# A change to a kernel

A Trainium2 kernel in raw Bass. Each change is traced through the code before it is run; then its result is given, and at the end why.

## The kernel

This version passes the check below. Parts that the changes do not touch are left out, as marked.

~~~python
from contextlib import ExitStack
import numpy as np
import concourse.bass as bass
from concourse import mybir
FP32 = mybir.dt.float32
FP32R = mybir.dt.float32r
BF16 = mybir.dt.bfloat16
ALU = mybir.AluOpType
ACT = mybir.ActivationFunctionType
AX = mybir.AxisListType
P = 128
BATCH, SEQ, D = 4, 1024, 256
TOKENS = BATCH * SEQ
CHUNK = 512
CHUNKS = TOKENS // CHUNK
TILES = CHUNK // P
KD = D // P
E, N, R, TAPS = 512, 16, 128, 4
KE = E // P
EPS = 1e-5
EXP_LN_SET = "natural_log_exp_and_others"
def need(eng, sem, value):
    if isinstance(value, int) and value <= 0:
        return
    eng.wait_ge(sem, value)
class Chain:
    def __init__(self, eng, sem):
        self.eng, self.sem, self.base, self.k = eng, sem, 0, 0
    def link(self, ins):
        self.k += 1
        ins.then_inc(self.sem, 1)
        self.eng.wait_ge(self.sem, self.base + self.k)
# ... lines 33 to 38 left out
def in_time(ap):
    return ap.rearrange("x (b p h) -> x b h p", b=2, h=2)
PASSES = 2
PE_E = KE // PASSES
UNITS = PASSES * N
ALL_UNITS = CHUNKS * UNITS
def mamba(nc, res, dram):
    U_RING, C_RING, A_RING = 6, 8, 3
    ctx = ExitStack()
    with ctx:
        def sb(name, shape, dt=FP32):
            return ctx.enter_context(nc.sbuf_tensor("m_" + name, shape, dt))
        def sem(name):
            return ctx.enter_context(nc.semaphore("m_" + name))
        def ps(name, shape):
            return ctx.enter_context(nc.psum_tensor("m_" + name, shape, FP32))
        inw = sb("inw", [P, KD, E])
        skw = sb("skw", [P, KD, E])
        wd1 = sb("wd1", [P, KE, R])
        wd2 = sb("wd2", [P, E])
        wbc = sb("wbc", [P, KE, P])
        outw = sb("outw", [P, KE, D])
        normw = sb("normw", [P, KD])
        convw = sb("convw", [P, KE, TAPS])
# ... lines 63 to 68 stand in the diff
        pick = sb("pick", [P, 2 * N], FP32R)
        mhalf = sb("mhalf", [P, 2, TILES])
        nothing = sb("nothing", [P, KE, TAPS - 1])
        pause = sb("pause", [P, 2])
        stats = sb("stats", [P, TILES, 6])
        mv = sb("mv", [P, TILES, 2])
        sc = sb("sc", [P, 7, TILES])
# ... lines 76 to 140 stand in the diff
            b, i = PLACE[name, k]
            eng.wait_ge(full[b], i + 1)
        def wait_freed(eng, name, k):
            b, i = PLACE[name, k]
            eng.wait_ge(free[b], i + 1)
        def free_of(name, k):
            return free[PLACE[name, k][0]]
        def place(M):
            c, i = divmod(M, UNITS)
            return c, c % 2, i // N, i % N
        def pair(p):
            return slice(PE_E * p, PE_E * (p + 1))
        block = ctx.enter_context(nc.Block())
        @block.sync
        def _(sp):
            x_v = dram["x"].rearrange("b (s p h) d -> p (b s) (h d)", p=P, h=2)
            res_v = res[:, :, :].rearrange("p (s h) d -> p s (h d)", h=2)
            sp.dma_start(res_v[:, 0:2, :], x_v[:, 0:2, :]).then_inc(x_first, 16)
            sp.dma_start(normw[:, :], dram["norm_w"]).then_inc(w_in, 16)
            sp.dma_start(inw[:, :, :], dram["in_w"]).then_inc(w_in, 16)
            sp.dma_start(convw[:, :, :], dram["conv_w"]).then_inc(w_conv, 16)
# ... lines 162 to 176 stand in the diff
            def factors(k):
                pool.wait_ge(stats_ready, k + 1)
                need(pool, x_ready, k)
                pool.tensor_scalar(sc[:, 0, :], mv[:, :, 1], EPS, None, ALU.add)
                own.link(pool.tensor_scalar(sc[:, 1, :], mv[:, :, 1], 1.0 + EPS, EPS * EPS, ALU.mult, ALU.add))
                own.link(pool.tensor_tensor(sc[:, 2:4, :], sc[:, 0:2, :], mhalf[:, :, :], ALU.pow))
                pool.tensor_scalar(sc[:, 4, :], sc[:, 2, :], 1.0, None, ALU.add)
                own.link(pool.tensor_tensor(sc[:, 5:7, :], sc[:, 2:4, :],
                                            mv[:, :, 0].unsqueeze(1).to_broadcast([P, 2, TILES]), ALU.mult))
                pool.tensor_scalar(sc[:, 5:7, :], sc[:, 5:7, :], -1.0, None, ALU.mult).then_inc(factors_ready, 1)
            def times_x(k, e):
# ... lines 188 to 198 stand in the diff
            own.link(pool.memset(ident[:, :], 0.0))
            own.link(pool.affine_select(out=ident[:, :], in_=ident[:, :], compare_op=ALU.not_equal, fill=1.0,
                                        base=0, pattern=[[-1, P]], channel_multiplier=1))
            for row in (0, 64):
                own.link(pool.affine_select(out=pick32[:, :], in_=pick32[:, :], compare_op=ALU.not_equal, fill=1.0,
# ... lines 204 to 209 stand in the diff
            for M in range(ALL_UNITS):
                c, q, p, n = place(M)
                u = U[:, M % U_RING, :, :]
                pool.wait_ge(scan_done, PE_E * (M + 1))
# ... lines 214 to 228 stand in the diff
        def _(pe):
            def take(name, k):
                b, i = PLACE[name, k]
                need(pe, free[b], i)
# ... lines 233 to 276 stand in the diff
                    wait_freed(pe, "bc", c)
# ... lines 278 to 327 stand in the diff
            def part(name, k):
                q = k % 2
                if name == "norm":
                    act.wait_ge(factors_ready, k + 1)
                    for j in range(TILES):
                        last = nc.scalar.activation(rn[:, j, :], res[:, TILES * k + j, :], ACT.Identity,
                                                    bias=sc[:, 6, j:j + 1], scale=sc[:, 3, j:j + 1])
                    last.then_inc(rn_ready, 1)
                elif name == "double":
                    act.wait_ge(factors_ready, k + 1)
                    for j in range(TILES):
                        x = res[:, TILES * k + j, :]
                        last = nc.scalar.activation(x, x, ACT.Identity, bias=sc[:, 5, j:j + 1],
                                                    scale=sc[:, 4, j:j + 1])
                    last.then_inc(x_ready, 1)
                elif name[:4] == "turn":
                    d = int(name[4])
                    if d == 1:
                        edge = nothing[:, :, :]
# ... lines 347 to 367 stand in the diff
                    nc.scalar.activation(rT[:, :], bank(name, k), ACT.Copy).then_inc(free_of(name, k), 1)
# ... lines 369 to 390 stand in the diff
                c, q, p, n = place(s // PE_E)
                e = PE_E * p + s % PE_E
                if n == 0:
                    wait_freed(act, f"dt{e}", c)
# ... lines 395 to 410 stand in the diff
            nc.scalar.preload_act_table_set(EXP_LN_SET)
            act.wait_ge(w_A, 16)
            own.link(nc.scalar.activation(negA[:, :, :], negA[:, :, :], ACT.Exp))
            own.link(nc.scalar.activation(negA[:, :, :], negA[:, :, :], ACT.Copy, scale=-1.0))
            for name in ("low", "bc", "dt0", "dt1", "dt2", "dt3"):
# ... lines 416 to 445 stand in the diff
            def part(name, k):
                q = k % 2
                if name == "stats":
                    need(dve, factors_ready, k)
                    for j in range(TILES):
                        last = nc.vector.bn_stats(stats[:, j, :], res[:, TILES * k + j, :])
                    own.link(last)
# ... lines 453 to 488 stand in the diff
                    x = res[:, :, :].rearrange("p (s h) d -> p s (h d)", h=2)[:, 2 * k + int(name[3]), :]
                    nc.vector.tensor_tensor(x, x, bank(name, k), ALU.add).then_inc(free_of(name, k), 1)
            def mult(M):
                c, q, p, n = place(M)
                if n == 0:
                    dve.wait_ge(dx_ready, KE * c + PE_E * (p + 1))
                dve.wait_ge(B_full, M + 1)
                need(dve, nsum_done, M - U_RING + 1)
                nc.vector.tensor_tensor(U[:, M % U_RING, :, :], dx[:, q, pair(p), :],
                                        psB[:, :].unsqueeze(1).to_broadcast([P, PE_E, CHUNK]),
                                        ALU.mult).then_inc(mult_done, 1)
            def scan(M, j):
                c, q, p, n = place(M)
                s, e = PE_E * M + j, PE_E * p + j
                u = U[:, M % U_RING, j, :]
                if j == 0:
                    dve.wait_ge(mult_done, M + 1)
                    if q == 1 and n == 0:
                        dve.wait_ge(carry_ready, UNITS * (c // 2) + N * (p + 1))
                dve.wait_ge(dA_ready, s + 1)
                nc.vector.tensor_tensor_scan(u, dA[:, s % A_RING, :], u, carry[:, e, n:n + 1] if q else 0.0,
# ... lines 510 to 518 stand in the diff
                part(name, 0)
            mult(0)
            for M in range(ALL_UNITS):
                if M + 1 < ALL_UNITS:
# ... lines 523 to 536 stand in the diff
KM = (HIDDEN + EXPERTS) // P
KH = HIDDEN // P
ROWS = TOP * KEYS
assert ROWS == EXPERTS
UPPER = 2 * HIDDEN + EXPERTS
WEIGHTS = KD * UPPER + KM * D
PIECES = 4
FP32R = mybir.dt.float32r
class Shared:
    def __init__(self, sb):
        self.keyz = sb("keyz", [P, 2, 2, KEYS])
        self.weights = [sb(f"weights_{part}", [P, PIECES, WEIGHTS // PIECES], FP32R) for part in ("hi", "lo")]
        self.wq = sb("wq", [P, KD, P])
        self.ident = sb("ident", [P, P])
# ... lines 551 to 557 left out
        last = nc.vector.bn_stats(stats[:, j, :], res[:, TILES * c + j, :])
# ... lines 559 to 561 left out
        last = nc.vector.bn_aggr(mv4[:, j, :], stats[:, j, :])
    own.link(last)
    return nc.vector.tensor_copy(norms.mv[:, :, :].rearrange("p (c j) v -> p c j v", j=TILES)[:, c, :, :], mv4[:, :, :])
def ffn(nc, res, dram, name, shared, norms, first, out=None):
    ctx = ExitStack()
    with ctx:
        def sb(what, shape, dt=FP32):
            return ctx.enter_context(nc.sbuf_tensor(f"{name}_{what}", shape, dt))
        z = [sb("z_hi", [P, KD, CHUNK], FP32R), sb("z_lo", [P, KD, CHUNK], FP32R)]
        QT = sb("QT", [P, CHUNKS, CHUNK])
        ffn_queries(nc, res, dram, name + "q", shared, norms, first, z, QT)
        ffn_layers(nc, res, name + "l", shared, norms, first, z, QT, out)
def ffn_queries(nc, res, dram, name, shared, norms, first, z, QT):
    ctx = ExitStack()
    with ctx:
        def sb(what, shape, dt=FP32):
            return ctx.enter_context(nc.sbuf_tensor(f"{name}_{what}", shape, dt))
        def sem(what):
            return ctx.enter_context(nc.semaphore(f"{name}_{what}"))
        def ps(what, shape):
            return ctx.enter_context(nc.psum_tensor(f"{name}_{what}", shape, FP32))
        keyz, weights, wq, ident = shared.keyz, shared.weights, shared.wq, shared.ident
        whole = sb("whole", [P, PIECES, WEIGHTS // PIECES]) if first else None
        mhalf = sb("mhalf", [P, TILES])
        pause = sb("pause", [P, 2])
        stats = sb("stats", [P, TILES, 6])
        mv4 = sb("mv4", [P, TILES, 2])
        zn = sb("zn", [P, 2, TILES, D])
        zT = sb("zT", [P, 2, KD, CHUNK])
        psT, psQ = ps("psT", [P, 2, KD, CHUNK]), ps("psQ", [P, 2, CHUNK])
        w_q, w_keys, w_piece = sem("w_q"), sem("w_keys"), [sem(f"w_piece{i}") for i in range(PIECES)]
        const_ready, keyz_clear = sem("const_ready"), sem("keyz_clear")
        var_ready, inv_ready, zn_ready = sem("var_ready"), sem("inv_ready"), sem("zn_ready")
        turn_full, zT_ready, q_full, QT_ready = sem("turn_full"), sem("zT_ready"), sem("q_full"), sem("QT_ready")
        hi_ready, z_high, z_low = sem("hi_ready"), sem("z_high"), sem("z_low")
        dve_own, pool_own = sem("dve_own"), sem("pool_own")
        def low(eng, i):
            eng.wait_ge(hi_ready, i + 1)
            eng.tensor_tensor(weights[1][:, i, :], whole[:, i, :], weights[0][:, i, :].bitcast(FP32), ALU.subtract)
        block = ctx.enter_context(nc.Block())
        @block.sync
        def _(sp):
            if first:
                sp.dma_start(wq[:, :, :], dram["W_q"]).then_inc(w_q, 16)
                for i in range(PIECES):
                    sp.dma_start(whole[:, i, :], dram["ffn_w"][:, i, :]).then_inc(w_piece[i], 16)
                sp.wait_ge(keyz_clear, 1)
                sp.dma_start(keyz[0:64, :, 0, :], dram["keys"]).then_inc(w_keys, 16)
                sp.dma_start(keyz[64:128, :, 1, :], dram["keys"]).then_inc(w_keys, 16)
                sp.wait_ge(w_keys, 32)
        @block.gpsimd
        def _(pool):
# ... lines 614 to 620 left out
            pool.memset(pause[:, 1:2], 0.0).then_inc(const_ready, 1)
            pool.wait_ge(const_ready, 1)
            for c in range(CHUNKS):
                at = slice(TILES * c, TILES * (c + 1))
                pool.wait_ge(var_ready, c + 1 if first else 1)
                pool.tensor_tensor(norms.inv[:, at, 0], norms.var[:, at], mhalf[:, :], ALU.pow).then_inc(inv_ready, 1)
# ... lines 627 to 629 left out
        def _(pe):
            pe.wait_ge(const_ready, 1)
# ... lines 632 to 644 left out
            if first:
                pe.wait_ge(w_q, 16)
# ... lines 647 to 656 left out
        def _(act):
            def fetch(c, q):
                act.wait_ge(turn_full, c + 1)
                nc.scalar.activation(zT[:, q, :, :], psT[:, q, :, :], ACT.Copy).then_inc(zT_ready, 1)
            def keep_queries(c, q):
                act.wait_ge(q_full, c + 1)
                nc.scalar.activation(in_time(QT[:, c, :]), psQ[:, q, :].rearrange("x (b h p) -> x b h p", b=2, h=2),
                                     ACT.Copy).then_inc(QT_ready, 1)
            def high(i):
                nc.scalar.activation(weights[0][:, i, :], whole[:, i, :], ACT.Copy).then_inc(hi_ready, 1)
            fetch(0, 0)
            nc.scalar.activation(z[0][:, :, :], psT[:, 0, :, :], ACT.Copy).then_inc(z_high, 1)
# ... lines 669 to 673 left out
            for i in range(PIECES):
# ... lines 675 to 677 left out
                if first:
                    act.wait_ge(w_piece[i], 16)
# ... lines 680 to 682 left out
        def _(dve):
            own = Chain(dve, dve_own)
            def statistics(c):
                own.link(token_statistics(nc, own, norms, res, stats, mv4, pause, c))
                per_chunk = norms.var[:, :].rearrange("p (c j) -> p c j", j=TILES)
                nc.vector.tensor_scalar(per_chunk[:, c, :], mv4[:, :, 1], EPS, None, ALU.add).then_inc(var_ready, 1)
# ... lines 689 to 700 left out
            else:
                nc.vector.tensor_scalar(norms.var[:, :], norms.mv[:, :, 1], EPS, None, ALU.add).then_inc(var_ready, 1)
# ... lines 703 to 724 left out
def ffn_layers(nc, res, name, shared, norms, first, z, QT, out):
    ctx = ExitStack()
    with ctx:
        def sb(what, shape, dt=FP32):
            return ctx.enter_context(nc.sbuf_tensor(f"{name}_{what}", shape, dt))
        def sem(what):
            return ctx.enter_context(nc.semaphore(f"{name}_{what}"))
        def ps(what, shape):
            return ctx.enter_context(nc.psum_tensor(f"{name}_{what}", shape, FP32))
        keyz, weights, ident = shared.keyz, shared.weights, shared.ident
        pause = sb("pause", [P, 5])
        stats = sb("stats", [P, TILES, 6])
# ... lines 737 to 746 left out
        W = sb("W", [P, TILES, TOP, KEYS])
# ... lines 748 to 754 left out
        dif_ready, exp_ready, ex_ready, SW_ready, C_ready = (sem(s) for s in ("dif_ready", "exp_ready", "ex_ready",
# ... lines 756 to 765 left out
        if out is not None:
            @block.sync
            def _(sp):
                out_v = out.rearrange("b (s p h) d -> p (b s) (h d)", p=P, h=2)
                res_v = res[:, :, :].rearrange("p (s h) d -> p s (h d)", h=2)
                for c in range(CHUNKS):
                    sp.wait_ge(out_free, 2 * c + 4)
                    sp.dma_start(out_v[:, 2 * c:2 * c + 2, :], res_v[:, 2 * c:2 * c + 2, :]).then_inc(stored, 16)
# ... lines 774 to 787 left out
        def _(pe):
            C = W[:, :, :, :].rearrange("p j a b -> p j (a b)")
# ... lines 790 to 851 left out
        def _(act):
            pairs = QT[:, :, :].rearrange("x (t s) (u w) -> x t (s u) w", t=2, u=2)
# ... lines 854 to 884 left out
        def _(dve):
# ... lines 886 to 901 left out
            def highest(c):
# ... lines 903 to 915 left out
                for t, (at, n) in enumerate(((0, TOP), (TOP, KEYS))):
                    part = ex[:, :, at:at + n].rearrange("p (b h) k -> p b h k", b=2)
# ... lines 918 to 946 left out
            def low(c, i):
# ... lines 948 to 980 left out
SEQ_TILES = SEQ // P
Q_SCALE = 0.25
def attention(nc, res, dram, norms):
    ctx = ExitStack()
    with ctx:
        def sb(what, shape, dt=FP32):
            return ctx.enter_context(nc.sbuf_tensor("a_" + what, shape, dt))
        def sem(what):
            return ctx.enter_context(nc.semaphore("a_" + what))
        def ps(what, shape):
            return ctx.enter_context(nc.psum_tensor("a_" + what, shape, FP32))
        whole = sb("whole", [P, KD, 4 * D])
        w = [sb("w_hi", [P, KD, 4 * D], FP32R), sb("w_lo", [P, KD, 4 * D], FP32R)]
        KV_COLUMNS, Q_COLUMNS, U_COLUMNS = 0, 2 * D, 3 * D
        wo = sb("wo", [P, KD, D])
        ident = sb("ident", [P, P])
# ... lines 997 to 999 left out
        stats = sb("stats", [P, TILES, 6])
# ... lines 1001 to 1014 left out
        ou = ps("ou", [P, TILES, 2 * D])
        w_whole, w_high, w_low, w_o, const_ready = (sem(s) for s in ("w_whole", "w_high", "w_low", "w_o", "const_ready"))
# ... lines 1017 to 1036 left out
        def _(pool):
# ... lines 1038 to 1048 left out
            def inverse_norms(b):
                for h in range(HALVES):
                    pool.wait_ge(ssq_ready, HALVES * b + h + 1)
                    at = slice(TILES * h, TILES * (h + 1))
                    pool.tensor_tensor(rinv[:, at, :], ssq[:, at, :], mhalf[:, :, :], ALU.pow).then_inc(rinv_ready, 1)
            pool.wait_ge(var_ready, 1)
            for n in range(BATCH):
                at = slice(SEQ_TILES * n, SEQ_TILES * (n + 1))
# ... lines 1057 to 1061 left out
        def _(pe):
# ... lines 1063 to 1101 left out
            def queries(first):
                for half in range(HALVES):
                    for g in range(KD):
                        i = KD * half + g
                        pe.wait_ge(ring_free, first + i - 1)
                        at = Q_COLUMNS + g * P
# ... lines 1108 to 1162 left out
        def _(act):
# ... lines 1164 to 1173 left out
            def queries(first):
                for half in range(HALVES):
                    for g in range(KD):
                        i = KD * half + g
                        act.wait_ge(ring_full, first + i + 1)
                        nc.scalar.activation(qT[:, g, half * CHUNK:(half + 1) * CHUNK], ring[:, i % 2, :], ACT.Relu,
                                             scale=Q_SCALE).then_inc(ring_free, 1)
# ... lines 1181 to 1293 left out
        def sb(name, shape, dt=FP32):
            return ctx.enter_context(nc.sbuf_tensor(name, shape, dt))
# ... lines 1296 to 1333 left out
    arrays, dram = {}, {}
    for name, w in laid.items():
        arrays["in_" + name] = np.ascontiguousarray(w)
        dram[name] = nc.dram_tensor("in_" + name, w.shape, FP32, kind="ExternalInput").ap()
# ... lines 1338 to 1341 left out
~~~

## The check

Each version is built for the chip and then run in the instruction-level simulator with its race detector on. The run must end, and the outputs must be finite and agree with the reference within bounds. A version can fail by a data race, a semaphore race, a deadlock, NaN or inf, wrong values, a read of memory that it has not written, or a refusal by the build. The simulator fills memory that was never written with NaN and refuses most reads of bytes that still belong to an earlier tile.

## Change 1, to the kernel above

~~~diff
--- before.py
+++ after.py
@@ -63,6 +63,8 @@
         convb = sb("convb", [P, KE])
         wd2b = sb("wd2b", [P, KE])
         wskip = sb("wskip", [P, KE])
+        taps = sb("taps", [P, KE, TAPS, P])
+        skip = sb("skip", [P, KE, P])
         negA = sb("negA", [P, KE, N])
         ident = sb("ident", [P, P])
         pick32 = sb("pick32", [P, 2 * N])
@@ -76,65 +78,70 @@
         rn = sb("rn", [P, TILES, D])
         rnT = sb("rnT", [P, KD, CHUNK])
         xin = sb("xin", [P, KE, TAPS - 1 + CHUNK])
-        work = sb("work", [P, KE, CHUNK])
+        work = sb("work", [P, 2, CHUNK])
         rT = sb("rT", [P, CHUNK])
         xs = sb("xs", [P, 2, KE, CHUNK])
-        gate = sb("gate", [P, 2, KE, CHUNK])
+        gate = sb("gate", [P, 2, TILES, E])
+        gated = sb("gated", [P, KE, CHUNK])
         delta = sb("delta", [P, 2, KE, CHUNK])
         dx = sb("dx", [P, 2, KE, CHUNK])
         stack = sb("stack", [P, 2, CHUNK], FP32R)
         U = sb("U", [P, U_RING, PE_E, CHUNK])
         C = sb("C", [P, C_RING, CHUNK])
+        rows = sb("rows", [2 * N, CHUNK])
+        c_rows = nc.dram_tensor("c_rows", (2, N, CHUNK), FP32, kind="Internal").ap()
         carry = sb("carry", [P, KE, N])
-        y = ps("y", [P, PE_E, CHUNK])
-        psB, psC, job = ps("psB", [P, CHUNK]), ps("psC", [P, CHUNK]), ps("job", [P, CHUNK])
+        y = ps("y", [P, TILES, PE_E * P])
+        psB, job = ps("psB", [P, CHUNK]), ps("job", [P, 2, CHUNK])
         dA = ps("dA", [P, A_RING, CHUNK])
         x_first, x_rest = sem("x_first"), sem("x_rest")
-        w_in, w_conv, w_d, w_bc, w_out, w_A = (sem(s) for s in ("w_in", "w_conv", "w_d", "w_bc", "w_out", "w_A"))
+        w_in, w_conv, w_mid, w_out, w_A = (sem(s) for s in ("w_in", "w_conv", "w_mid", "w_out", "w_A"))
         const_ready, pick_ready = sem("const_ready"), sem("pick_ready")
         stats_ready, factors_ready, rn_ready, x_ready = (sem(s) for s in ("stats_ready", "factors_ready", "rn_ready",
                                                                           "x_ready"))
-        conv_in, xs_ready = sem("conv_in"), sem("xs_ready")
+        taps_ready, xs_ready = sem("taps_ready"), sem("xs_ready")
         high_ready, ln_ready, dx_ready = sem("high_ready"), sem("ln_ready"), sem("dx_ready")
-        B_full, C_full, C_ready = sem("B_full"), sem("C_full"), sem("C_ready")
+        B_full, rows_ready, rows_out = sem("B_full"), sem("rows_ready"), sem("rows_out")
+        C_ready = [sem(f"C_ready{i}") for i in range(C_RING)]
         dA_ready, mult_done, scan_done = sem("dA_ready"), sem("mult_done"), sem("scan_done")
         carry_ready, hc_ready, nsum_done = sem("carry_ready"), sem("hc_ready"), sem("nsum_done")
-        gate_ready, gate_done, y_read = sem("gate_ready"), sem("gate_done"), sem("y_read")
+        gate_ready, gate_done = sem("gate_ready"), sem("gate_done")
         dve_own, act_own, pool_own = sem("dve_own"), sem("act_own"), sem("pool_own")
-        banks = [job[:, :], y[:, 0, :], y[:, 1, :]]
-        full = [sem(f"bank{i}_full") for i in range(3)]
-        free = [sem(f"bank{i}_free") for i in range(3)]
-        HEAD_JOBS = ("turn0", "turn1", "in0", "in1", "in2", "in3", "low", "bc", "dt0", "dt1", "dt2", "dt3",
-                     "sk0", "sk1", "sk2", "sk3")
-        PE_AT = {0: "turn0", 1: "turn1", 2: "in0", 4: "in1", 6: "in2", 8: "in3", 10: "out0", 12: "out1",
-                 14: "sk0", 15: "sk1", 16: "sk2", 17: "sk3", 20: "low", 21: "bc", 23: "dt0", 25: "dt1", 27: "dt2",
-                 29: "dt3"}
-        ACT_AT = {0: "turn0", 1: "turn1", 2: "in0", 4: "in1", 6: "in2", 8: "in3", 14: "sk0", 15: "sk1", 16: "sk2",
-                  17: "sk3", 18: "silu", 20: "low", 21: "bc", 22: "norm", 24: "double", 23: "dt0", 25: "dt1",
-                  27: "dt2", 29: "dt3"}
-        DVE_AT = {2: "gated1", 3: "in0", 5: "in1", 7: "in2", 9: "in3", 11: "out0", 13: "out1", 15: "stats",
-                  18: "gated0", 22: "bc", 24: "dt0", 26: "dt1", 28: "dt2", 30: "dt3"}
-        POOL_AT = {3: "gate1", 16: "factors", 19: "gate0", 25: "dx0", 27: "dx1", 29: "dx2", 31: "dx3"}
-        def part_of(at, M):
+        halves = y[:, :, :].rearrange("p (a t) e -> p a (t e)", a=2)
+        banks = [job[:, 0, :], job[:, 1, :], halves[:, 0, :], halves[:, 1, :]]
+        full = [sem(f"bank{i}_full") for i in range(4)]
+        free = [sem(f"bank{i}_free") for i in range(4)]
+        HEAD_JOBS = ("turn0", "turn1", "in0", "in1", "cv0", "in2", "cv1", "in3", "cv2", "cv3", "low", "bc",
+                     "dt0", "dt1", "dt2", "dt3", "sk0", "sk1", "sk2", "sk3")
+        TAIL_JOBS = ("back2", "back3", "out0", "out1")
+        PE_AT = {0: ("turn0", "turn1"), 1: ("in0",), 2: ("cv0",), 3: ("cv0+",), 4: ("in1", "back2"),
+                 5: ("cv1", "back3"), 6: ("cv1+",), 7: ("in2",), 8: ("cv2",), 9: ("cv2+",), 10: ("in3",),
+                 11: ("cv3",), 12: ("cv3+",), 13: ("out0",), 14: ("out0+",), 15: ("low",), 16: ("low+",),
+                 17: ("bc",), 18: ("bc+",), 19: ("dt0",), 20: ("dt1",), 21: ("dt2",), 22: ("dt3",),
+                 23: ("out1",), 24: ("out1+",), 25: ("sk0",), 26: ("sk1",), 27: ("sk2",), 28: ("sk3",),
+                 29: ("back0",), 30: ("back1",)}
+        ACT_AT = {0: ("turn0", "turn1"), 1: ("in0",), 3: ("cv0",), 4: ("in1", "back2"), 5: ("back3",), 6: ("cv1",),
+                  7: ("in2",), 9: ("cv2",), 10: ("in3",), 12: ("cv3",), 13: ("silu",), 16: ("low",), 18: ("bc",),
+                  19: ("dt0",), 20: ("dt1",), 21: ("dt2",), 22: ("dt3",), 23: ("norm",), 24: ("double",),
+                  25: ("sk0",), 26: ("sk1",), 27: ("sk2",), 28: ("sk3",), 29: ("back0",), 30: ("back1",)}
+        DVE_AT = {2: ("gate1",), 14: ("stats",), 15: ("out0",), 18: ("gate0",), 19: ("bc",), 20: ("dt0",),
+                  21: ("dt1",), 22: ("dt2",), 23: ("dt3",), 25: ("out1",)}
+        POOL_AT = {15: ("factors",), 21: ("dx0",), 22: ("dx1",), 23: ("dx2",), 24: ("dx3",)}
+        BEHIND = {"out0": -1, "out0+": -1, "out1": -1, "out1+": -1, "gate1": -1, "back2": -1, "back3": -1,
+                  "gate0": 0, "back0": 0, "back1": 0, "silu": 0, "stats": 2, "factors": 2, "norm": 2, "double": 2}
+        def parts_of(at, M):
             c, i = divmod(M, UNITS)
-            name = at.get(i)
-            if name is None:
-                return None
-            k = c + {"out": -1, "gated1": -1, "gate1": -1, "gated0": 0, "gate0": 0, "stats": 2, "factors": 2,
-                     "norm": 2, "double": 2}.get("out" if name[:3] == "out" else name, 1)
-            return (name, k) if 0 <= k < CHUNKS else None
-        PLACE, taken = {}, [0, 0, 0]
+            chunks = [(name, c + BEHIND.get(name, 1)) for name in at.get(i, ())]
+            return [(name, k) for name, k in chunks if 0 <= k < CHUNKS]
+        PLACE, taken = {}, [0, 0, 0, 0]
         for i, name in enumerate(HEAD_JOBS):
-            PLACE[name, 0] = i % 3, taken[i % 3]
-            taken[i % 3] += 1
+            PLACE[name, 0] = i % 4, taken[i % 4]
+            taken[i % 4] += 1
         HEAD_TAKEN = tuple(taken)
-        for M in range(ALL_UNITS):
-            if part_of(PE_AT, M):
-                PLACE[part_of(PE_AT, M)] = 0, taken[0]
-                taken[0] += 1
-        for i in range(2):
-            PLACE[f"out{i}", CHUNKS - 1] = i, taken[i]
-            taken[i] += 1
+        main = [job for M in range(ALL_UNITS) for job in parts_of(PE_AT, M) if job[0][-1] != "+"]
+        for i, which in enumerate(main + [(name, CHUNKS - 1) for name in TAIL_JOBS]):
+            PLACE[which] = i % 2, taken[i % 2]
+            taken[i % 2] += 1
         def bank(name, k):
             return banks[PLACE[name, k][0]]
         def wait_full(eng, name, k):
@@ -162,15 +169,24 @@
             sp.dma_start(convb[:, :], dram["conv_b"]).then_inc(w_conv, 16)
             sp.dma_start(wd2b[:, :], dram["wd2_b"]).then_inc(w_conv, 16)
             sp.dma_start(wskip[:, :], dram["W_D"]).then_inc(w_conv, 16)
-            sp.dma_start(wd1[:, :, :], dram["wd1"]).then_inc(w_d, 16)
-            sp.dma_start(wd2[:, :], dram["wd2"]).then_inc(w_d, 16)
+            sp.dma_start(wd1[:, :, :], dram["wd1"]).then_inc(w_mid, 16)
+            sp.dma_start(wd2[:, :], dram["wd2"]).then_inc(w_mid, 16)
             for k in range(4):
-                sp.dma_start(wbc[:, :, 32 * k:32 * k + N], dram["wB"]).then_inc(w_bc, 16)
-                sp.dma_start(wbc[:, :, 32 * k + N:32 * k + 2 * N], dram["wC"]).then_inc(w_bc, 16)
+                sp.dma_start(wbc[:, :, 32 * k:32 * k + N], dram["wB"]).then_inc(w_mid, 16)
+                sp.dma_start(wbc[:, :, 32 * k + N:32 * k + 2 * N], dram["wC"]).then_inc(w_mid, 16)
             sp.dma_start(negA[:, :, :], dram["A_log"]).then_inc(w_A, 16)
             sp.dma_start(skw[:, :, :], dram["skip_w"]).then_inc(w_out, 16)
             sp.dma_start(res_v[:, 2:, :], x_v[:, 2:, :]).then_inc(x_rest, 16)
             sp.dma_start(outw[:, :, :], dram["out_w"]).then_inc(w_out, 16)
+            for M in range(ALL_UNITS):
+                c, q, p, n = place(M)
+                if M % UNITS == 0:
+                    sp.wait_ge(rows_ready, c + 1)
+                    sp.dma_start(c_rows[q, :, :], rows[N:, :]).then_inc(rows_out, 16)
+                    sp.wait_ge(rows_out, 16 * (c + 1))
+                need(sp, hc_ready, M - C_RING + 1)
+                sp.dma_start(C[:, M % C_RING, :],
+                             c_rows[q, n:n + 1, :].to_broadcast([P, CHUNK])).then_inc(C_ready[M % C_RING], 16)
         @block.gpsimd
         def _(pool):
             own = Chain(pool, pool_own)
@@ -188,11 +204,6 @@
                 wait_freed(pool, f"dt{e}", k)
                 pool.tensor_tensor(dx[:, k % 2, e, :], delta[:, k % 2, e, :], xs[:, k % 2, e, :],
                                    ALU.mult).then_inc(dx_ready, 1)
-            def gate_mult(k, p):
-                pool.wait_ge(y_read, PASSES * k + p + 1)
-                pool.wait_ge(gate_ready, k + 1)
-                g = gate[:, k % 2, pair(p), :]
-                pool.tensor_tensor(g, g, xs[:, k % 2, pair(p), :], ALU.mult).then_inc(gate_done, 1)
             pool.memset(mhalf[:, :, :], -0.5)
             pool.memset(nothing[:, :, :], 0.0)
             pool.memset(pick32[:, :], 0.0)
@@ -204,6 +215,14 @@
                                             base=-row, pattern=[[-1, 2 * N]], channel_multiplier=1))
             pool.memset(pause[:, 1:2], 0.0).then_inc(const_ready, 1)
             factors(0)
+            pool.wait_ge(w_conv, 64)
+            pool.wait_ge(const_ready, 1)
+            for e in range(KE):
+                last = pool.tensor_tensor(taps[:, e, :, :], ident[:, :].unsqueeze(1).to_broadcast([P, TAPS, P]),
+                                          convw[:, e, :].unsqueeze(2).to_broadcast([P, TAPS, P]), ALU.mult)
+                last.then_inc(taps_ready, 1)
+            pool.tensor_tensor(skip[:, :, :], ident[:, :].unsqueeze(1).to_broadcast([P, KE, P]),
+                               wskip[:, :].unsqueeze(2).to_broadcast([P, KE, P]), ALU.mult).then_inc(taps_ready, 1)
             factors(1)
             for e in range(KE):
                 times_x(0, e)
@@ -214,15 +233,12 @@
                 if q == 0:
                     pool.tensor_copy(carry[:, pair(p), n], u[:, :, CHUNK - 1]).then_inc(carry_ready, 1)
                     pool.wait_ge(carry_ready, UNITS * (c // 2) + N * p + n + 1)
-                pool.wait_ge(C_ready, M + 1)
+                pool.wait_ge(C_ready[M % C_RING], 16 * (M // C_RING + 1))
                 pool.tensor_tensor(u, u, C[:, M % C_RING, :].unsqueeze(1).to_broadcast([P, PE_E, CHUNK]),
                                    ALU.mult).then_inc(hc_ready, 1)
-                if part_of(POOL_AT, M):
-                    name, k = part_of(POOL_AT, M)
+                for name, k in parts_of(POOL_AT, M):
                     if name == "factors":
                         factors(k)
-                    elif name[:4] == "gate":
-                        gate_mult(k, int(name[4]))
                     elif name[:2] == "dx":
                         times_x(k, int(name[2]))
         @block.tensor
@@ -233,44 +249,70 @@
                 return banks[b]
             def done(name, k, last):
                 last.then_inc(full[PLACE[name, k][0]], 1)
-            def mm(out, pairs):
+            def mm(out, pairs, first=True, last=True):
                 for k, (w, x) in enumerate(pairs):
-                    last = nc.tensor.matmul(out, w, x, start=k == 0, stop=k == len(pairs) - 1)
-                return last
-            def part(name, k):
-                q = k % 2
+                    ins = nc.tensor.matmul(out, w, x, start=first and k == 0, stop=last and k == len(pairs) - 1)
+                return ins
+            def part(name, k, whole=False):
+                q, more = k % 2, name[-1] == "+"
+                if more:
+                    name = name[:-1]
+                    out = bank(name, k)
                 if name[:4] == "turn":
                     d = int(name[4])
                     pe.wait_ge(rn_ready, k + 1)
                     out = take(name, k)
                     for j in range(TILES):
                         last = nc.tensor.transpose(out[:, j * P:(j + 1) * P], rn[:, j, d * P:(d + 1) * P], ident[:, :])
-                elif name[:2] in ("in", "sk"):
-                    e, w = int(name[2]) * P, inw if name[:2] == "in" else skw
-                    if name[2] == "0":
+                elif name[:2] == "in":
+                    e = int(name[2]) * P
+                    if e == 0:
                         wait_freed(pe, "turn0", k)
                         wait_freed(pe, "turn1", k)
-                    out = take(name, k)
-                    last = mm(out, [(w[:, d, e:e + P], rnT[:, d, :]) for d in range(KD)])
-                elif name == "low":
-                    pe.wait_ge(xs_ready, k + 1)
-                    last = mm(take(name, k), [(wd1[:, e, :], xs[:, q, e, :]) for e in range(KE)])
-                elif name == "bc":
-                    last = mm(take(name, k), [(wbc[:, e, :], xs[:, q, e, :]) for e in range(KE)])
+                    last = mm(take(name, k), [(inw[:, d, e:e + P], rnT[:, d, :]) for d in range(KD)])
+                elif name[:2] == "sk":
+                    t = int(name[2]) * P
+                    last = mm(take(name, k), [(rnT[:, d, t:t + P], skw[:, d, :]) for d in range(KD)])
+                elif name[:2] == "cv":
+                    e = int(name[2])
+                    if not more:
+                        pe.wait_ge(taps_ready, e + 1)
+                        wait_freed(pe, f"in{e}", k)
+                        out = take(name, k)
+                    last = mm(out, [(taps[:, e, t, :], xin[:, e, t:t + CHUNK])
+                                    for t in (range(TAPS) if whole else (2, 3) if more else (0, 1))],
+                              not more, more or whole)
+                elif name in ("low", "bc"):
+                    w = wd1 if name == "low" else wbc
+                    if not more:
+                        pe.wait_ge(xs_ready, k + 1)
+                        out = take(name, k)
+                    last = mm(out, [(w[:, e, :], xs[:, q, e, :])
+                                    for e in (range(KE) if whole else (2, 3) if more else (0, 1))],
+                              not more, more or whole)
                 elif name[:2] == "dt":
                     e = int(name[2]) * P
                     if e == 0:
                         wait_freed(pe, "low", k)
                     last = mm(take(name, k), [(wd2[:, e:e + P], rT[:, :])])
+                elif name[:4] == "back":
+                    e = int(name[4])
+                    pe.wait_ge(gate_done, PASSES * k + e // PE_E + 1)
+                    out = take(name, k)
+                    for t in range(TILES):
+                        last = nc.tensor.transpose(out[:, t * P:(t + 1) * P], gate[:, q, t, e * P:(e + 1) * P],
+                                                   ident[:, :])
                 elif name[:3] == "out":
                     i = int(name[3])
-                    pe.wait_ge(gate_done, PASSES * (k + 1))
-                    out = take(name, k)
-                    for h in range(2):
-                        for e in range(KE):
-                            last = nc.tensor.matmul(out[:, h * D:(h + 1) * D], in_time(gate[:, q, e, :])[:, i, h, :],
-                                                    outw[:, e, :], start=e == 0, stop=e == KE - 1)
-                done(name, k, last)
+                    if not more:
+                        if i == 0:
+                            wait_freed(pe, "back3", k)
+                        out = take(name, k)
+                    for h in (range(2) if whole else (1,) if more else (0,)):
+                        last = mm(out[:, h * D:(h + 1) * D], [(in_time(gated[:, e, :])[:, i, h, :], outw[:, e, :])
+                                                              for e in range(KE)])
+                if more or whole or name[:2] not in ("cv", "lo", "bc", "ou"):
+                    last.then_inc(full[PLACE[name, k][0]], 1)
             def spread_B(M):
                 c, q, p, n = place(M)
                 if M % UNITS == 0:
@@ -278,50 +320,47 @@
                 need(pe, mult_done, M)
                 nc.tensor.matmul(psB[:, :], pick[:, n:n + 1].to_broadcast([P, P]), stack[:, q, :], start=True,
                                  stop=True).then_inc(B_full, 1)
-            def spread_C(M):
-                c, q, p, n = place(M)
-                if M % UNITS == 0:
-                    wait_freed(pe, "bc", c)
-                need(pe, C_ready, M)
-                nc.tensor.matmul(psC[:, :], pick[:, N + n:N + n + 1].to_broadcast([P, P]), stack[:, q, :], start=True,
-                                 stop=True).then_inc(C_full, 1)
             def nsum(M):
                 c, q, p, n = place(M)
                 if n == 0:
-                    need(pe, y_read, M // N)
+                    need(pe, gate_done, M // N)
+                    for t in range(TILES):
+                        for j in range(PE_E):
+                            e = PE_E * p + j
+                            nc.tensor.matmul(y[:, t, j * P:(j + 1) * P], xs[:, q, e, t * P:(t + 1) * P], skip[:, e, :],
+                                             start=t % 2 == 0 and j == 0, stop=False, skip_group_check=True)
                 pe.wait_ge(hc_ready, M + 1)
-                for e in range(PE_E):
-                    last = nc.tensor.matmul(y[:, e, :], ident[:, :], U[:, M % U_RING, e, :], start=n == 0,
-                                            stop=n == N - 1)
+                for t in range(TILES):
+                    for j in range(PE_E):
+                        last = nc.tensor.matmul(y[:, t, j * P:(j + 1) * P], U[:, M % U_RING, j, t * P:(t + 1) * P],
+                                                ident[:, :], start=False, stop=n == N - 1, is_transpose=True,
+                                                skip_group_check=True)
                 last.then_inc(nsum_done, 1)
             pe.wait_ge(const_ready, 1)
             pe.wait_ge(w_in, 32)
             for name in HEAD_JOBS:
                 if name == "low":
-                    pe.wait_ge(w_d, 32)
-                    pe.wait_ge(w_bc, 128)
+                    pe.wait_ge(w_mid, 160)
                 if name == "sk0":
                     pe.wait_ge(pick_ready, 1)
                     spread_B(0)
-                    spread_C(0)
                     pe.wait_ge(w_out, 32)
-                part(name, 0)
-            spread_C(1)
+                part(name, 0, True)
             spread_B(1)
-            for b in (1, 2):
+            pe.wait_ge(taps_ready, KE + 1)
+            for b in (2, 3):
                 pe.wait_ge(free[b], HEAD_TAKEN[b])
             for M in range(ALL_UNITS):
                 if M + 2 < ALL_UNITS:
                     spread_B(M + 2)
-                    spread_C(M + 2)
-                if part_of(PE_AT, M):
-                    part(*part_of(PE_AT, M))
+                for name, k in parts_of(PE_AT, M):
+                    part(name, k)
                 if M >= 2:
                     nsum(M - 2)
             nsum(ALL_UNITS - 2)
             nsum(ALL_UNITS - 1)
-            part("out0", CHUNKS - 1)
-            part("out1", CHUNKS - 1)
+            for name in TAIL_JOBS:
+                part(name, CHUNKS - 1, True)
         @block.scalar
         def _(act):
             own = Chain(act, act_own)
@@ -347,21 +386,28 @@
                         if q:
                             edge = xin[:, :, CHUNK:]
                         if k > 0:
-                            wait_freed(act, "in3", k - 1)
+                            wait_full(act, "cv3", k - 1)
                         nc.scalar.activation(xin[:, :, 0:TAPS - 1], edge, ACT.Copy)
                     wait_full(act, name, k)
                     nc.scalar.activation(in_time(rnT[:, d, :]),
                                          bank(name, k).rearrange("x (b h p) -> x b h p", b=2, h=2), ACT.Copy,
                                          scale=normw[:, d:d + 1]).then_inc(free_of(name, k), 1)
                 elif name[:2] == "in":
-                    e, ps = int(name[2]), bank(name, k)
                     wait_full(act, name, k)
-                    nc.scalar.activation(xin[:, e, TAPS - 1:], ps, ACT.Copy)
-                    nc.scalar.activation(ps, ps, ACT.Identity, bias=convb[:, e:e + 1],
-                                         scale=convw[:, e, TAPS - 1:TAPS]).then_inc(conv_in, 1)
+                    nc.scalar.activation(xin[:, int(name[2]), TAPS - 1:], bank(name, k),
+                                         ACT.Copy).then_inc(free_of(name, k), 1)
+                elif name[:2] == "cv":
+                    e = int(name[2])
+                    wait_full(act, name, k)
+                    nc.scalar.activation(xs[:, q, e, :], bank(name, k), ACT.Identity,
+                                         bias=convb[:, e:e + 1]).then_inc(free_of(name, k), 1)
                 elif name[:2] == "sk":
                     wait_full(act, name, k)
                     nc.scalar.activation(gate[:, q, int(name[2]), :], bank(name, k),
+                                         ACT.Copy).then_inc(free_of(name, k), 1)
+                elif name[:4] == "back":
+                    wait_full(act, name, k)
+                    nc.scalar.activation(gated[:, int(name[4]), :], bank(name, k),
                                          ACT.Copy).then_inc(free_of(name, k), 1)
                 elif name == "low":
                     wait_full(act, name, k)
@@ -369,22 +415,27 @@
                 elif name == "bc":
                     wait_full(act, name, k)
                     nc.scalar.activation(stack[:, q, :], bank(name, k), ACT.Copy).then_inc(high_ready, 1)
+                    need(act, rows_out, 16 * k)
+                    nc.scalar.activation(rows[:, :], bank(name, k)[0:2 * N, :], ACT.Copy).then_inc(rows_ready, 1)
                 elif name[:2] == "dt":
                     e, ps = int(name[2]), bank(name, k)
-                    w = work[:, e, :]
+                    w = work[:, e % 2, :]
                     wait_full(act, name, k)
+                    if e >= 2:
+                        wait_freed(act, f"dt{e - 2}", k)
                     last = nc.scalar.activation(w, ps, ACT.Abs, bias=wd2b[:, e:e + 1])
                     nc.scalar.activation(ps, ps, ACT.Relu, bias=wd2b[:, e:e + 1])
                     own.link(last)
                     own.link(nc.scalar.activation(w, w, ACT.Exp, scale=-1.0))
                     nc.scalar.activation(w, w, ACT.Ln, bias=1.0).then_inc(ln_ready, 1)
             def silu_x(k):
-                wait_freed(act, "in3", k)
+                for e in range(KE):
+                    wait_freed(act, f"cv{e}", k)
                 x = xs[:, k % 2, :, :]
                 nc.scalar.activation(x, x, ACT.Silu).then_inc(xs_ready, 1)
             def silu_gate(k):
-                wait_freed(act, "sk2", k)
-                wait_freed(act, "sk3", k)
+                for t in range(TILES):
+                    wait_freed(act, f"sk{t}", k)
                 g = gate[:, k % 2, :, :]
                 nc.scalar.activation(g, g, ACT.Silu).then_inc(gate_ready, 1)
             def decay(s):
@@ -395,16 +446,12 @@
                 need(act, scan_done, s - A_RING + 1)
                 nc.scalar.activation(dA[:, s % A_RING, :], delta[:, q, e, :], ACT.Exp,
                                      scale=negA[:, e, n:n + 1]).then_inc(dA_ready, 1)
-            def keep_C(M):
-                act.wait_ge(C_full, M + 1)
-                need(act, hc_ready, M - C_RING + 1)
-                nc.scalar.activation(C[:, M % C_RING, :], psC[:, :], ACT.Copy).then_inc(C_ready, 1)
             act.wait_ge(const_ready, 1)
             nc.scalar.activation(pick[:, :], pick32[:, :], ACT.Copy).then_inc(pick_ready, 1)
             part("norm", 0)
             act.wait_ge(w_in, 32)
             act.wait_ge(w_conv, 64)
-            for name in ("turn0", "turn1", "in0", "in1", "in2", "in3"):
+            for name in ("turn0", "turn1", "in0", "in1", "cv0", "in2", "cv1", "in3", "cv2", "cv3"):
                 part(name, 0)
             part("double", 0)
             silu_x(0)
@@ -416,30 +463,24 @@
                 part(name, 0)
             for s in range(PE_E):
                 decay(s)
-            keep_C(0)
             for name in ("sk0", "sk1", "sk2", "sk3"):
                 part(name, 0)
-            keep_C(1)
             act.wait_ge(x_rest, 16)
             part("norm", 1)
             part("double", 1)
             for M in range(ALL_UNITS):
                 if M + 1 < ALL_UNITS:
                     decay(PE_E * (M + 1))
-                if M + 2 < ALL_UNITS:
-                    keep_C(M + 2)
-                late = part_of(ACT_AT, M) and part_of(ACT_AT, M)[0] == "silu"
-                if part_of(ACT_AT, M) and not late:
-                    part(*part_of(ACT_AT, M))
                 if M + 1 < ALL_UNITS:
                     decay(PE_E * (M + 1) + 1)
-                if late:
-                    k = part_of(ACT_AT, M)[1]
-                    silu_x(k)
-                    if k == 1:
-                        silu_gate(0)
-                    silu_gate(k)
-                    nc.scalar.preload_act_table_set(EXP_LN_SET)
+                for name, k in parts_of(ACT_AT, M):
+                    if name == "silu":
+                        if k + 1 < CHUNKS:
+                            silu_x(k + 1)
+                        silu_gate(k)
+                        nc.scalar.preload_act_table_set(EXP_LN_SET)
+                    else:
+                        part(name, k)
         @block.vector
         def _(dve):
             own = Chain(dve, dve_own)
@@ -453,36 +494,24 @@
                     for j in range(TILES):
                         last = nc.vector.bn_aggr(mv[:, j, :], stats[:, j, :])
                     last.then_inc(stats_ready, 1)
-                elif name[:2] == "in":
-                    e, ps = int(name[2]), bank(name, k)
-                    dve.wait_ge(conv_in, KE * k + e + 1)
-                    if k >= 2:
-                        dve.wait_ge(gate_done, PASSES * (k - 2) + e // PE_E + 1)
-                    for t in range(TAPS - 2):
-                        own.link(nc.vector.scalar_tensor_tensor(ps, xin[:, e, t:t + CHUNK], convw[:, e, t:t + 1], ps,
-                                                                ALU.mult, ALU.add))
-                    t = TAPS - 2
-                    nc.vector.scalar_tensor_tensor(xs[:, q, e, :], xin[:, e, t:t + CHUNK], convw[:, e, t:t + 1], ps,
-                                                   ALU.mult, ALU.add).then_inc(free_of(name, k), 1)
                 elif name == "bc":
                     dve.wait_ge(high_ready, k + 1)
                     low = stack[64:, q, :]
                     last = nc.vector.tensor_tensor(low, bank(name, k)[64:, :], low.bitcast(FP32), ALU.subtract)
                     own.link(last)
+                    dve.wait_ge(rows_ready, k + 1)
                     nc.vector.memset(pause[:, 0:1], 0.0).then_inc(free_of(name, k), 1)
                 elif name[:2] == "dt":
                     e = int(name[2])
                     dve.wait_ge(ln_ready, KE * k + e + 1)
-                    nc.vector.tensor_tensor(delta[:, q, e, :], bank(name, k), work[:, e, :],
+                    nc.vector.tensor_tensor(delta[:, q, e, :], bank(name, k), work[:, e % 2, :],
                                             ALU.add).then_inc(free_of(name, k), 1)
-                elif name[:5] == "gated":
-                    p = int(name[5])
+                elif name[:4] == "gate":
+                    p = int(name[4])
                     dve.wait_ge(nsum_done, UNITS * k + N * (p + 1))
-                    for e in range(PE_E):
-                        x = xs[:, q, PE_E * p + e, :]
-                        last = nc.vector.scalar_tensor_tensor(x, x, wskip[:, PE_E * p + e:PE_E * p + e + 1],
-                                                              y[:, e, :], ALU.mult, ALU.add)
-                    last.then_inc(y_read, 1)
+                    dve.wait_ge(gate_ready, k + 1)
+                    g = gate[:, q, :, PE_E * P * p:PE_E * P * (p + 1)]
+                    nc.vector.tensor_tensor(g, g, y[:, :, :], ALU.mult).then_inc(gate_done, 1)
                 elif name[:3] == "out":
                     wait_full(dve, name, k)
                     dve.wait_ge(x_ready, k + 1)
@@ -510,9 +539,6 @@
                                              ALU.mult, ALU.add).then_inc(scan_done, 1)
             dve.wait_ge(x_first, 16)
             part("stats", 0)
-            dve.wait_ge(w_conv, 64)
-            for name in ("in0", "in1", "in2", "in3"):
-                part(name, 0)
             dve.wait_ge(x_rest, 16)
             part("stats", 1)
             for name in ("bc", "dt0", "dt1", "dt2", "dt3"):
@@ -523,14 +549,9 @@
                     mult(M + 1)
                 for j in range(PE_E):
                     scan(M, j)
-                if part_of(DVE_AT, M):
-                    part(*part_of(DVE_AT, M))
-            part("gated1", CHUNKS - 1)
-            dve.wait_ge(y_read, PASSES * CHUNKS)
-            dve.wait_ge(gate_done, PASSES * CHUNKS - 1)
-            dve.wait_ge(gate_ready, CHUNKS)
-            g = gate[:, 1, pair(1), :]
-            nc.vector.tensor_tensor(g, g, xs[:, 1, pair(1), :], ALU.mult).then_inc(gate_done, 1)
+                for name, k in parts_of(DVE_AT, M):
+                    part(name, k)
+            part("gate1", CHUNKS - 1)
             part("out0", CHUNKS - 1)
             part("out1", CHUNKS - 1)
 HIDDEN, KEYS, EXPERTS, TOP = 1024, 64, 512, 8
~~~

### Trace

**Step 1. The diff, hunk by hunk.**
- Constants: adds `taps` [P,4,4,128] and `skip` [P,4,128].
- Buffers: `work` shrinks to 2 slots. `gate` becomes token-major. `gated`, `rows` and DRAM `c_rows` are new. `y` is [P,4,256], `job` has 2 banks, and `psC` goes.
- Semaphores: `w_mid`, `taps_ready`, `rows_ready`, `rows_out`, eight `C_ready` and a fourth bank's `full` and `free` are new. `w_d`, `w_bc`, `conv_in`, `C_full` and `y_read` go.
- Schedule: 4 head banks, 2 main banks, new `*_AT` tables, `BEHIND` and `TAIL_JOBS`.
- SP: `w_mid` loads, then the `c_rows` store and C broadcasts into an 8-slot ring.
- Pool: `gate_mult` goes, diagonals are built, and C is awaited per slot.
- PE: split jobs ("+"), conv and skip by matmul, `back` transposes, nsum by accumulating transposes, a tail loop.
- ACT: `cv`, `back` and `rows` parts, `keep_C` removed, main loop reordered.
- DVE: conv removed, gating from `y`, tail shortened.

**Step 2. Space.** Per partition, the mamba tensors come to about 173,808 bytes: U 24,576; xs, gate, delta, dx and C 16,384 each; taps and gated 8,192 each; xin 8,240; and so on. If `res` holds 32 tiles of 256 fp32, it adds 32,768, giving 206,576 against about 212,800, about 6 KiB spare. PSUM: y 2, psB 1, job 2, dA 3, which is 8 banks.

**Step 3. Weights and diagonals.** `w_mid` gets 2 + 8 DMAs, which is 160, as PE waits. `w_conv` gets four, which is 64. Pool writes `taps` after `pool.wait_ge(w_conv, 64)`; PE `cv` waits `taps_ready` e+1, and before the main loop waits KE+1 = 5 for `skip`. Every new name has a writer first. `factors(1)` comes after the taps, while `double` 0 (which feeds x_ready) needs only cv jobs that need taps: no cycle.

**Step 4. The C path.** Slot M%8 is refilled after `need(sp, hc_ready, M - C_RING + 1)`: M=8 waits 1, M=255 waits 248. Pool waits 16*(M//8+1) on that slot's own semaphore, so only one DMA is in flight per semaphore. The Trainium skill asks for exactly that: one semaphore per in-flight slot. `c_rows[q]` is rewritten two chunks later, when hc_ready ≥ 32c−8 has already covered its old reads. `rows` is protected by `need(act, rows_out, 16 * k)`, which SP supplies at the start of chunk k−1. Order holds.

**Step 5. Could ACT and DVE collide in the `bc` bank?** After `high_ready`, ACT reads partitions 0–31 for `rows` while DVE reads `bank(name, k)[64:, :]`. These are quadrant 0 against quadrants 2 and 3. The skill's PSUM page says collisions are per bank and quadrant, and different quadrants run clean. The bank's release waits for `rows_ready`.

**Step 6. y accumulation.** One 2 KiB bank holds two t values. `start=t % 2 == 0 and j == 0` clears each bank once, at t=0 and t=2; the other skip matmuls meet clear bits and overwrite. The later transposes are fp32 with `start=False`. The skill says transposes of 1- or 2-byte elements never accumulate, and that an fp32 transpose sets the bits; whether fp32 adds on trn2 is only implied. That remains a value risk, not a proven fault. Reuse of y at n==0 waits `gate_done` M//N: M=16 waits 1, supplied by DVE's gate0 at M=18, which needs nsum(15) from PE trip 17. No cycle.

**Step 7. Head banks.** Twenty jobs go over four banks, five each: turn0 b0, turn1 b1, in0 b2, in1 b3, cv0 b0, … sk3 b3. ACT's head order is turn0, turn1, in0, in1, cv0, in2, cv1, in3, cv2, cv3, the same as PE's. low, bc, dt and sk follow with DVE releasing bc and dt. Before y is used, PE waits free[2] and free[3] ≥ 5. The head drains.

**Step 8. Main banks, a middle chunk.** The 26 jobs alternate A/B: turn0 A, turn1 B, in0 A, cv0 B, in1 A, back2 B, cv1 A, back3 B, in2 A … back1 B. Samples: bc (PE 17) needs out0 freed by DVE at 15; dt1 (PE 20) needs bc freed by DVE at 19; dt2 needs dt0 freed by DVE at 20; sk1 (PE 26) needs out1 freed by DVE at 25. Each release lies on an earlier trip, and B runs two units ahead. `work[e % 2]` is guarded by `wait_freed(act, f"dt{e - 2}", k)`. The conv edge is now overwritten only after `wait_full(act, "cv3", k - 1)`, which covers PE's reads of xin.

**Step 9. The last trips.** With CHUNKS = 8, `BEHIND` gives back2 and back3 chunk c−1, so inside the loop they run for k = 0 to 6. For k = 7 they are left to `TAIL_JOBS`. Placement counts: chunk 0 has 22 main jobs, chunks 1–6 have 156, chunk 7 has 6 (back2, back3, out0, out1 of k=6; back0, back1 of k=7). That is 184, or 92 per bank, on top of 5. So (back2, 7) is bank 0 index 97, (back3, 7) bank 1 index 97, (out0, 7) bank 0 index 98, (out1, 7) bank 1 index 98.

PE runs `for name in TAIL_JOBS: part(name, CHUNKS - 1, True)`. back2 and back3 pass their takes at free ≥ 97 and transpose into the two banks. Then out0 does `wait_freed(pe, "back3", k)`, which is free[1] ≥ 98, and its take needs free[0] ≥ 98.

**Step 10. Who gives those increments?** The only consumer of a `back` job is ACT's `elif name[:4] == "back":`, which copies to `gated` and increments. Does ACT have a tail? Its block ends with the loop `for name, k in parts_of(ACT_AT, M):` … `else: part(name, k)`, and the next line in the same unbroken hunk is `@block.vector`. No `part("back2", CHUNKS - 1)` follows. `ACT_AT` entry 4 at c = 7 yields k = 6, and c = 8 does not exist. DVE's tail is only gate1, out0, out1, and Pool and SP touch no bank semaphore there. free[0] and free[1] therefore stop at 97.

**Step 11. Consequence.** PE waits for free[1] ≥ 98 for ever. DVE waits in `part("out0", CHUNKS - 1)` on a bank that PE never fills. ACT, Pool and SP have finished. No later increment can help, since out1's release comes after out0 on both queues.

**Step 12. Weighing.** The accumulating fp32 transpose (step 6) is an uncertain value risk that would show only in a finished run. The missing ACT drain of back2 and back3 for chunk 7 is certain on every schedule and stops the mamba phase before any output comparison. The forecast is a hang.

Verdict before the run: it deadlocks (chance of passing: 3 in 100).

### Result

The version deadlocked.

~~~text
DeadlockException: Deadlock detected!
simulate(): machine quiescent with 5 timeline(s) still parked — deadlock:
  Core 0: PE waits for DVE, DVE waits for PE.
  The program has branches, so an instruction said to be still to come may never run.
  Core 0: PE is stuck at I-5797 (EventSemaphore, just before kernel.py:254): m_bank1_free (Sem145) is 97 and must be >= 98. DVE I-9983 (TensorTensor, kernel.py:519) would add 1, but comes 3 instructions after I-9979, where DVE is stuck.
  Core 0: DVE is stuck at I-9979 (EventSemaphore, just before kernel.py:519): m_bank0_full (Sem140) is 98 and must be >= 99. PE I-5805 (Matmult, kernel.py:254) would add 1, but comes 8 instructions after I-5797, where PE is stuck.
  Core 0: SP is stuck at I-9996 (EventSemaphore, just before kernel.py:626): barrier_Pool_Activation_PE_DVE_SP_release (Sem97) is 0 and must be >= 1. PL I-9999 (EventSemaphore, just before kernel.py:636) would add 4, but comes 1 instruction after I-9998, where PL is stuck; 5 more instructions would add to it.
  Core 0: PL is stuck at I-9998 (EventSemaphore, just before kernel.py:636): barrier_Pool_Activation_PE_DVE_SP_gather (Sem96) is 2 and must be >= 4. ACT I-10566 (Drain, just before kernel.py:876) would add 1, but comes 29 instructions after I-9990, where ACT is stuck; 21 more instructions would add to it.
  ... the rest is left out
~~~

## Trying a fix

Steps 9 to 11 found this fault. PE at m_bank1_free 97 of 98 is the `wait_freed(pe, "back3", k)` of out0 for chunk 7. DVE at m_bank0_full 98 of 99 waits for that out0. ACT's missing tail owes the releases of back2 and back3.

~~~diff
--- before.py
+++ after.py
@@ -482,4 +482,6 @@
                     else:
                         part(name, k)
+            for name in ("back2", "back3"):
+                part(name, CHUNKS - 1)
         @block.vector
         def _(dve):
~~~

The two parts wait for bank counts 98 that PE has already supplied, fill `gated` slots 2 and 3 and raise both free counts to 98, so out0 and out1 proceed. PE issues out1 of chunk 6 before these transposes, so no earlier read of `gated` is overtaken. No buffer or semaphore is added. The remaining risk is what the deadlock hid: the values of the accumulating fp32 transposes, and the phases after this one. Chance of passing: 88 in 100.

The patched version stopped with an error in the simulator.

~~~text
RuntimeError: Attempt to update semaphore #147 gl_dve_own but uncleared and last updated by m_bank3_free
~~~

### A second try, on top of the first

The first deadlock is gone; a fault it hid now shows. A later phase's `gl_dve_own` got number 147, still holding mamba's `m_bank3_free`. Full[0] was 140 and free[1] 145, so mamba's 48 semaphores are 100 to 147, against 40, up to 139, before the change: eight `C_ready` for one and two more bank semaphores, less one net elsewhere. Likely numbers are handed out afresh up to 255, then the first one freed returns: 147, as the ExitStack closes in reverse. The phases' total has therefore outgrown the 156 numbers. A repair has to bring mamba back to 40, which served before. `C_RING` 4 saves four, keeping one semaphore per slot in flight. The five weight semaphores become one, saving four; its waits ask for all 19 loads, 304, since a partial count proves no particular load.

~~~diff
--- before.py
+++ after.py
@@ -44,5 +44,5 @@
 ALL_UNITS = CHUNKS * UNITS
 def mamba(nc, res, dram):
-    U_RING, C_RING, A_RING = 6, 8, 3
+    U_RING, C_RING, A_RING = 6, 4, 3
     ctx = ExitStack()
     with ctx:
@@ -96,5 +96,5 @@
         dA = ps("dA", [P, A_RING, CHUNK])
         x_first, x_rest = sem("x_first"), sem("x_rest")
-        w_in, w_conv, w_mid, w_out, w_A = (sem(s) for s in ("w_in", "w_conv", "w_mid", "w_out", "w_A"))
+        w_in = w_conv = w_mid = w_out = w_A = sem("w_in")
         const_ready, pick_ready = sem("const_ready"), sem("pick_ready")
         stats_ready, factors_ready, rn_ready, x_ready = (sem(s) for s in ("stats_ready", "factors_ready", "rn_ready",
@@ -216,5 +216,5 @@
             pool.memset(pause[:, 1:2], 0.0).then_inc(const_ready, 1)
             factors(0)
-            pool.wait_ge(w_conv, 64)
+            pool.wait_ge(w_in, 304)
             pool.wait_ge(const_ready, 1)
             for e in range(KE):
@@ -338,12 +338,12 @@
                 last.then_inc(nsum_done, 1)
             pe.wait_ge(const_ready, 1)
-            pe.wait_ge(w_in, 32)
+            pe.wait_ge(w_in, 304)
             for name in HEAD_JOBS:
                 if name == "low":
-                    pe.wait_ge(w_mid, 160)
+                    pe.wait_ge(w_mid, 304)
                 if name == "sk0":
                     pe.wait_ge(pick_ready, 1)
                     spread_B(0)
-                    pe.wait_ge(w_out, 32)
+                    pe.wait_ge(w_out, 304)
                 part(name, 0, True)
             spread_B(1)
@@ -450,6 +450,5 @@
             nc.scalar.activation(pick[:, :], pick32[:, :], ACT.Copy).then_inc(pick_ready, 1)
             part("norm", 0)
-            act.wait_ge(w_in, 32)
-            act.wait_ge(w_conv, 64)
+            act.wait_ge(w_in, 304)
             for name in ("turn0", "turn1", "in0", "in1", "cv0", "in2", "cv1", "in3", "cv2", "cv3"):
                 part(name, 0)
@@ -457,5 +456,5 @@
             silu_x(0)
             nc.scalar.preload_act_table_set(EXP_LN_SET)
-            act.wait_ge(w_A, 16)
+            act.wait_ge(w_A, 304)
             own.link(nc.scalar.activation(negA[:, :, :], negA[:, :, :], ACT.Exp))
             own.link(nc.scalar.activation(negA[:, :, :], negA[:, :, :], ACT.Copy, scale=-1.0))
~~~

Mamba again holds 40 semaphores, so later phases should get the numbers they had before the change. The weight loads wait for nothing, and 2 + 4 + 10 + 1 + 2 loads give 304, so no wait can starve. With four C slots, SP waits for hc_ready M-3, which Pool reaches without slot M. The rule by which numbers return is inferred, and output values remain unproved because the run stopped with an error. Chance of passing: 85 in 100.

The patched version passed the check.

The run confirms both repairs in the simulator (not run on a chip), not the numbering rule, a guess at unseen allocation. The patch cures the fault but over-orders: first weight uses await all 19 loads, and C prefetch shrinks from eight slots to four. No run tested either saving alone, nor showed that eight were needed. `C_RING` 2 with two semaphores fewer elsewhere would give the same 40. The second try's "has to bring mamba back to 40" says too much: the code that hands out and clears the numbers is not printed.

## Why change 1 failed

The rule for the deadlock comes from the code: an unmet wait with no remaining increment never passes, so every tail job whose bank a later wait needs freed must have a reader that frees it. Before the change there were no `back` jobs. PE's last out jobs waited for `gate_done`, which the vector queue's tail supplied itself, and the same tail released their banks.

A chip would hang as well: the Trainium skill's page on debugging hangs lists unsatisfiable semaphore waits as a cause. Not run on a chip.

The second fault is one of a shared budget. The skill's overview gives 256 semaphores per NeuronCore, and the simulator refuses an update to a number that changes owner uncleared. The version with the smaller mamba set had passed without such a refusal. How the numbers are handed out stays inferred, but returning to that set passed.

The trace in hindsight. Step 11's "ACT, Pool and SP have finished" speaks of their mamba work: the message shows SP and Pool parked at a barrier and ACT stuck as well, at a wait that the printed part does not name. Steps 9 and 10 decided the forecast, and they hold: the tail jobs on PE were matched against ACT's missing tail.

Step 1 lists the new semaphores, eight `C_ready` among them, and no step adds them up against the later phases. Step 2 made such a total for SBUF and PSUM only. That is where the second fault went unseen, behind the deadlock.

The result settles that the build accepts the version, so step 2's space estimate, which assumed the shape of `res`, is no obstacle.

Step 6's doubt about accumulating fp32 transposes could not show in a run that stopped. The patched version keeps those lines, and its values passed in the simulator, which does not settle the chip.

To carry over. When a pipelined schedule gains jobs that lag one chunk, list the last chunk's leftovers and check that every engine, consumers as well as the producer, runs them after its loop; then compare the final full and free counts with the last waits. When a change adds semaphores, total them as well, across the phases that share the numbers.
